# A change to a kernel

A Trainium2 kernel in Tile for eight cores. Each change is traced through the code before it is run; then its result is given, and at the end why.

## The inputs

From the reference program:

~~~python
kernel_name = 'mk_xattn_seq_d2_seqx_r8_ac713a'
~~~

The reference program's inputs, by name, type and shape, before any split over the cores:

~~~text
x: bfloat16 [128, 64, 128]
ctx_512: bfloat16 [128, 64, 64]
fside_BxSxS_0: bfloat16 [128, 64, 64]
L0_xattn_a_ln1_g: bfloat16 [128]
L0_xattn_a_ln1_b: bfloat16 [128]
L0_xattn_a_ln2_g: bfloat16 [64]
L0_xattn_a_ln2_b: bfloat16 [64]
L0_xattn_a_Wq: bfloat16 [128, 128]
L0_xattn_a_bq: bfloat16 [128]
L0_xattn_a_Wk: bfloat16 [64, 128]
L0_xattn_a_bk: bfloat16 [128]
L0_xattn_a_Wv: bfloat16 [64, 128]
L0_xattn_a_bv: bfloat16 [128]
L0_xattn_a_Wo: bfloat16 [128, 128]
L0_xattn_a_bo: bfloat16 [128]
L0_xattn_v_ln1_g: bfloat16 [128]
L0_xattn_v_ln1_b: bfloat16 [128]
L0_xattn_v_ln2_g: bfloat16 [64]
L0_xattn_v_ln2_b: bfloat16 [64]
L0_xattn_v_Wq: bfloat16 [128, 128]
L0_xattn_v_bq: bfloat16 [128]
L0_xattn_v_Wk: bfloat16 [64, 128]
L0_xattn_v_bk: bfloat16 [128]
L0_xattn_v_Wv: bfloat16 [64, 128]
L0_xattn_v_bv: bfloat16 [128]
L0_xattn_v_Wo: bfloat16 [128, 128]
L0_xattn_v_bo: bfloat16 [128]
L0_xattn_ln_g: bfloat16 [128]
L0_xattn_ln_b: bfloat16 [128]
L0_xattn_fc_W: bfloat16 [128, 128]
L0_xattn_fc_b: bfloat16 [128]
L1_xattn_Wq: bfloat16 [128, 128]
L1_xattn_bq: bfloat16 [128]
L1_xattn_Wk: bfloat16 [64, 128]
L1_xattn_bk: bfloat16 [128]
L1_xattn_Wv: bfloat16 [64, 128]
L1_xattn_bv: bfloat16 [128]
L1_xattn_Wo: bfloat16 [128, 128]
L1_xattn_bo: bfloat16 [128]
~~~

## The kernel

This version passes the check below. Lines that stand in the diff are not repeated here, as marked.

~~~python
# ... lines 1 to 4 stand in the diff
OP = mybir.AluOpType
AX = mybir.AxisListType
G = 2
EPS = 1e-5
SCALE = 128.0 ** -0.5
def input_shard_spec():
    a = ("core_a", "core_b", "hbm")
    return {"x": (a, None, None), "ctx_512": (a, None, None), "fside_BxSxS_0": (a, None, None)}
def kernel(tc, ins, outs):
    nc = tc.nc
    pe, act, dve, pool, sp = nc.tensor, nc.scalar, nc.vector, nc.gpsimd, nc.sync
    L0 = lambda n: ins["L0_xattn_" + n]
    L1 = lambda n: ins["L1_xattn_" + n]
    col = lambda ap: ap[:].rearrange("(p o) -> p o", o=1)
    act.preload_act_table_set("natural_log_exp_and_others")
    with (
        tc.sbuf_pool(name="sb", bufs=1) as sb,
        tc.psum_pool(name="po", bufs=1) as po,
        tc.psum_pool(name="pst", bufs=1) as pst,
        tc.psum_pool(name="ps", bufs=4) as ps,
    ):
        cnt = [0]
        def S(shape, dt=BF, name=None):
            cnt[0] += 1
            return sb.tile(shape, dt, name="%s_%d" % (name or "t", cnt[0]))
        def PS(dt=F32):
            cnt[0] += 1
            return ps.tile([128, 512 if dt == F32 else 1024], dt, name="ps%d" % cnt[0], tag="rot")
        xs = [S([128, 4, 128], name="x") for _ in range(G)]
        cf = [S([128, 8, 64], name="cf") for _ in range(G)]
        c1 = [S([128, 4, 64], name="c1") for _ in range(G)]
        wq = [S([128, 128], name="wq") for _ in range(2)]
        wo = [S([128, 128], name="wo") for _ in range(2)]
        wk, wv = S([128, 128], name="wk"), S([128, 128], name="wv")
        fcw, wq1, wo1 = S([128, 128], name="fcw"), S([128, 128], name="wq1"), S([128, 128], name="wo1")
        wk1, wv1 = S([64, 128], name="wk1"), S([64, 128], name="wv1")
        V = {}
        for n in ("g2", "b2", "g1a", "g1v", "b1a", "b1v", "bqa", "bqv", "bva", "bvv", "boa", "bov", "fcb", "lng", "lnb",
                  "q1", "v1", "o1"):
            V[n] = S([128, 1], name=n)
        xv = ins["x"][:, :, :].rearrange("b s d -> (b s) d")
        def load_x(e, g):
            e.dma_start(out=xs[g][:], in_=xv[512 * g:512 * g + 512, :].rearrange("(p t) d -> p t d", t=4))
        def load_a(e, g):
            e.dma_start(out=cf[g][0:64], in_=ins["ctx_512"][8 * g:8 * g + 8, :, :].rearrange("b k c -> k b c"))
        def load_v(e, g):
            e.dma_start(out=cf[g][64:128], in_=ins["fside_BxSxS_0"][8 * g:8 * g + 8, :, :].rearrange("b k c -> k b c"))
        def load_c1(e, g):
            e.dma_start(out=c1[g][64:128], in_=ins["ctx_512"][8 * g + 4:8 * g + 8, :, :].rearrange("b k c -> k b c"))
        def ld(e, dst, src):
            e.dma_start(out=dst, in_=src)
        ident = S([128, 128], name="ident")
        pool.memset(ident[:], 0.0)
        pool.affine_select(out=ident[:], in_=ident[:], compare_op=OP.not_equal, fill=1.0, base=0,
                           pattern=[[-1, 128]], channel_multiplier=1)
        b2d = S([128, 2], name="b2d")
        dve.memset(b2d[:], 0.0)
        load_x(sp, 0)
        load_a(act, 0)
        load_v(sp, 0)
        ld(act, wk[0:64], L0("a_Wk")[:, :])
        ld(sp, wk[64:128], L0("v_Wk")[:, :])
        ld(pool, V["g2"][0:64], col(L0("a_ln2_g")))
        ld(pool, V["g2"][64:128], col(L0("v_ln2_g")))
        ld(sp, wq[0][:], L0("a_Wq")[:, :])
        ld(sp, wq[1][:], L0("v_Wq")[:, :])
        ld(pool, V["g1a"][:], col(L0("a_ln1_g")))
        ld(pool, V["g1v"][:], col(L0("v_ln1_g")))
        ld(pool, V["b1a"][:], col(L0("a_ln1_b")))
        ld(pool, V["b1v"][:], col(L0("v_ln1_b")))
        ld(pool, V["bqa"][:], col(L0("a_bq")))
        ld(pool, V["bqv"][:], col(L0("v_bq")))
        load_x(sp, 1)
        load_a(sp, 1)
        load_v(sp, 1)
        ld(sp, wv[0:64], L0("a_Wv")[:, :])
        ld(sp, wv[64:128], L0("v_Wv")[:, :])
        ld(sp, wo[0][:], L0("a_Wo")[:, :])
        ld(sp, wo[1][:], L0("v_Wo")[:, :])
        ld(pool, b2d[0:64, 0:1], col(L0("a_ln2_b")))
        ld(pool, b2d[64:128, 1:2], col(L0("v_ln2_b")))
        ld(pool, V["bva"][:], col(L0("a_bv")))
        ld(pool, V["bvv"][:], col(L0("v_bv")))
        ld(pool, V["boa"][:], col(L0("a_bo")))
        ld(pool, V["bov"][:], col(L0("v_bo")))
        ld(sp, wq1[:], L1("Wq")[:, :])
        ld(sp, wk1[:], L1("Wk")[:, :])
        ld(sp, fcw[:], L0("fc_W")[:, :])
        ld(pool, V["lng"][:], col(L0("ln_g")))
        ld(pool, V["lnb"][:], col(L0("ln_b")))
        ld(pool, V["fcb"][:], col(L0("fc_b")))
        ld(pool, V["q1"][:], col(L1("bq")))
        ld(sp, wv1[:], L1("Wv")[:, :])
        ld(sp, wo1[:], L1("Wo")[:, :])
        load_c1(sp, 0)
        load_c1(sp, 1)
        ld(pool, V["v1"][:], col(L1("bv")))
        ld(pool, V["o1"][:], col(L1("bo")))
        eps = S([128, 1], F32, name="eps")
        dve.memset(eps[:], EPS)
        ones = S([128, 128], name="onesbd")
        dve.memset(ones[:], 0.0)
        dve.memset(ones[0:64, 0:64], 1.0)
        dve.memset(ones[64:128, 64:128], 1.0)
        cen = S([128, 128], name="cen")
        dve.memset(cen[:], 0.0)
        dve.memset(cen[0:64, 0:64], -1.0 / 64)
        dve.memset(cen[64:128, 64:128], -1.0 / 64)
# ... lines 113 to 333 stand in the diff
            pc4 = pc[:].rearrange("p (h j q) -> p h j q", h=2, j=4)
            for h in range(2):
                for j in range(4):
                    for i in range(2):
                        mm(pc4[HS[i], h, j], ch[HS[i], j, h, :], eT[HS[i], h, j, :])
# ... lines 339 to 400 stand in the diff
            for j in range(4):
                mm(pc[0:64, 64 * j:64 * j + 64], cf[g][0:64, j, :], eT[0:64, j, :])
                mm(pc[64:128, 64 * j:64 * j + 64], c1[g][64:128, j, :], eT[64:128, j, :])
# ... lines 404 to 432 stand in the diff
~~~

## The check

Each version is built for the chip and then run in the instruction-level simulator with its race detector on. The run must end, and the outputs must be finite and agree with the reference within bounds. A version can fail by a data race, a semaphore race, a deadlock, NaN or inf, wrong values, a read of memory that it has not written, or a refusal by the build. The simulator fills memory that was never written with NaN and refuses most reads of bytes that still belong to an earlier tile. Tile gives a tile its slot at its first write; tiles of one tag take their slots in the order in which the code first writes them, while other ready work may be reordered; a deadlock over slots is found when the kernel is built.

## Change 1, to the kernel above

~~~diff
--- before.py
+++ after.py
@@ -1,4 +1,5 @@
 from concourse import mybir
+from concourse.libnrt import PhysicalAddress, get_dma_mask_from_physical, logical_to_physical_core_id
 BF = mybir.dt.bfloat16
 F32 = mybir.dt.float32
 AF = mybir.ActivationFunctionType
@@ -113,221 +114,275 @@
         dve.tensor_tensor(cen[:], cen[:], ident[:], op=OP.add)
         sel = S([8, 8, 64], name="sel")
         dve.tensor_copy(sel[:], ident[0:8, 0:8].unsqueeze(2).to_broadcast([8, 8, 64]))
-        sel0 = S([2, 2, 128], name="sel0")
-        dve.tensor_copy(sel0[:], ident[0:2, 0:2].unsqueeze(2).to_broadcast([2, 2, 128]))
+        one = S([1, 128], name="one")
+        dve.memset(one[:], 1.0)
+        cen1 = S([128, 128], name="cen1")
+        dve.tensor_scalar(cen1[:], ident[:], -1.0 / 128, None, op0=OP.add)
         def mm(out, lhsT, rhs, start=True, stop=True, skip=False):
             pe.matmul(out, lhsT=lhsT, rhs=rhs, start=start, stop=stop, skip_group_check=skip)
         def tr(out, in_):
             k = in_.shape[0]
-            p0 = 0
             pe.transpose(out, in_, ident[0:k, 0:k])
-        def rstd(var, shape, name):
-            r = S(shape, F32, name=name)
-            act.activation(r[:], var, AF.Ln, bias=eps[:, 0:1])
-            act.activation(r[:], r[:], AF.Exp, scale=-0.5)
+        D = [dict() for _ in range(G)]
+        W = {}
+        HS = [slice(0, 64), slice(64, 128)]
+        bl = lambda t_, h: t_[:].rearrange("d (t h j pp) -> d h j t pp", t=4, h=2, j=4)[:, h]
+        def rstd(st, m, n, name):
+            d, q, r = S([128, m], F32), S([128, m], F32), S([128, m], F32, name=name)
+            dve.tensor_tensor(d[:], st[:, :, 1], st[:, :, 4], op=OP.subtract)
+            dve.tensor_tensor(q[:], st[:, :, 2], st[:, :, 5], op=OP.add)
+            dve.scalar_tensor_tensor(d[:], d[:], n / 4.0, d[:], op0=OP.mult, op1=OP.mult)
+            dve.tensor_tensor(q[:], q[:], d[:], op=OP.add)
+            act.activation(q[:], q[:], AF.Ln, bias=eps[:, 0:1], scale=1.0 / n)
+            act.activation(r[:], q[:], AF.Exp, scale=-0.5)
             return r
-        D = [dict() for _ in range(G)]
+        def scaled_T(src, r, name):
+            dg = S([128, 4, 128], name="dg")
+            for t in range(4):
+                dve.tensor_scalar(dg[:, t, :], ident[:], r[:, t:t + 1], None, op0=OP.mult)
+            pt = PS()
+            for t in range(4):
+                mm(pt[:, 128 * t:128 * t + 128], src[:, t, :], dg[:, t, :])
+            out = S([128, 512], name=name)
+            act.copy(out[:], pt[:])
+            return out
         def stage_x(g):
             d = D[g]
-            st, mv = S([128, 4, 6], F32), S([128, 4, 2], F32)
+            st = S([128, 4, 6], F32)
             for t in range(4):
                 dve.bn_stats(st[:, t, :], xs[g][:, t, :])
-            for t in range(4):
-                dve.bn_aggr(mv[:, t, :], st[:, t, :])
-            r = rstd(mv[:, :, 1], [128, 4], "rx")
-            xh = S([128, 4, 128], name="xh")
-            for t in range(4):
-                dve.tensor_scalar(xh[:, t, :], xs[g][:, t, :], mv[:, t, 0:1], r[:, t:t + 1], op0=OP.subtract, op1=OP.mult)
-            pt = PS(BF)
-            for t in range(4):
-                tr(pt[:, 128 * t:128 * t + 128], xh[:, t, :])
-            d["xhT"] = S([128, 512], name="xhT")
-            dve.tensor_copy(d["xhT"][:], pt[:, 0:512])
+            yield 0.8
+            r = rstd(st, 4, 128, "rx")
+            yield 0.8
+            d["xhT"] = scaled_T(xs[g], r, "xhT")
+            yield 2.0
+        def stage_xT(g):
+            d = D[g]
             pt = PS(BF)
             for t in range(4):
                 tr(pt[:, 128 * t:128 * t + 128], xs[g][:, t, :])
             d["xT"] = S([128, 512], name="xT")
             act.copy(d["xT"][:], pt[:, 0:512])
+            yield 0
         def stage_c(g):
             d = D[g]
-            st, mv = S([128, 8, 6], F32), S([128, 8, 2], F32)
+            st = S([128, 8, 6], F32)
             for b in range(8):
                 dve.bn_stats(st[:, b, :], cf[g][:, b, :])
-            for b in range(8):
-                dve.bn_aggr(mv[:, b, :], st[:, b, :])
-            r = rstd(mv[:, :, 1], [128, 8], "rc")
+            yield 1.1
+            r = rstd(st, 8, 64, "rc")
+            yield 0.8
             ch = S([128, 4, 2, 64], name="ch")
             d["ch"] = ch
             dve.tensor_tensor(ch[:].rearrange("p j h c -> p h j c"), cf[g][:].rearrange("p (h j) c -> p h j c", h=2),
                               r[:].rearrange("p (h j) -> p h j", h=2).unsqueeze(3).to_broadcast([128, 2, 4, 64]), op=OP.mult)
+            yield 0.7
             pt = PS(BF)
             for j in range(4):
                 tr(pt[:, 128 * j:128 * j + 128], ch[:, j, :, :].rearrange("p h c -> p (h c)"))
             d["chT"] = S([128, 4, 128], name="chT")
             dve.tensor_copy(d["chT"][:].rearrange("p j k -> p (j k)"), pt[:, 0:512])
+            yield 1.0
+        def stage_cT(g):
+            d = D[g]
+            cr = S([64, 4, 2, 64], name="cr")
+            pool.tensor_copy(cr[:], cf[g][0:64].rearrange("p (h j) c -> p j h c", h=2))
             pt = PS(BF)
-            ca = cf[g][0:64].rearrange("p (h j) c -> p j h c", h=2)
-            cr = S([64, 4, 2, 64], name="cr")
-            pool.tensor_copy(cr[:], ca)
             for j in range(4):
                 tr(pt[:, 64 * j:64 * j + 64], cr[:, j, :, :].rearrange("p h c -> p (h c)"))
             d["cT"] = S([128, 4, 64], name="cT")
             act.copy(d["cT"][:].rearrange("p j k -> p (j k)"), pt[:, 0:256])
-        stage_x(0)
-        stage_c(0)
-        pq = PS(BF)
-        for i in range(2):
-            tr(pq[:, 128 * i:128 * i + 128], wq[i][:])
-        wqT = S([128, 2, 128], name="wqT")
-        dve.tensor_copy(wqT[:].rearrange("p a d -> p (a d)"), pq[:, 0:256])
-        wkg = S([128, 128], name="wkg")
-        g2f = S([128, 1], F32, name="g2f")
-        dve.tensor_copy(g2f[:], V["g2"][:])
-        g2s = S([128, 1], F32, name="g2s")
-        dve.tensor_scalar(g2s[:], V["g2"][:], SCALE, None, op0=OP.mult)
-        dve.tensor_scalar(wkg[:], wk[:], g2s[:, 0:1], None, op0=OP.mult)
-        pk = PS()
-        mm(pk[:, 0:128], wkg[:], cen[:])
-        wkc = S([128, 128], name="wkc")
-        dve.tensor_copy(wkc[:], pk[:, 0:128])
-        g1f = S([128, 2], F32, name="g1f")
-        dve.tensor_copy(g1f[:, 0:1], V["g1a"][:])
-        dve.tensor_copy(g1f[:, 1:2], V["g1v"][:])
-        pm = PS()
-        for i in range(2):
-            mm(pm[:, 64 * i:64 * i + 64], wqT[:, i, :], wkc[:, 64 * i:64 * i + 64])
-        mav = S([128, 128], name="mav")
-        for i in range(2):
-            dve.tensor_scalar(mav[:, 64 * i:64 * i + 64], pm[:, 64 * i:64 * i + 64], g1f[:, i:i + 1], None, op0=OP.mult)
-        pb = PS()
-        for i, n in enumerate("av"):
-            mm(pb[:, i:i + 1], wq[i][:], V["b1" + n][:])
-        qb = S([128, 2], name="qb")
-        for i, n in enumerate("av"):
-            dve.tensor_tensor(qb[:, i:i + 1], pb[:, i:i + 1], V["bq" + n][:], op=OP.add)
-        pb = PS()
-        for i in range(2):
-            for h in range(2):
-                mm(pb[64 * h:64 * h + 64, i:i + 1], wkc[:, 64 * i:64 * i + 64], qb[:, i:i + 1])
-        biasP = S([128, 2], F32, name="biasP")
-        dve.tensor_copy(biasP[:], pb[:, 0:2])
-        stage_x(1)
-        stage_c(1)
-        wvg = S([128, 128], name="wvg")
-        dve.tensor_scalar(wvg[:], wv[:], g2f[:, 0:1], None, op0=OP.mult)
-        pk = PS()
-        mm(pk[:, 0:128], wvg[:], cen[:])
-        wvc = S([128, 128], name="wvc")
-        dve.tensor_copy(wvc[:], pk[:, 0:128])
-        pv = PS()
-        for i in range(2):
-            mm(pv[64 * i:64 * i + 64, 0:128], wvc[:, 64 * i:64 * i + 64], wo[i][:])
-        for i in range(2):
-            mm(pv[:, 128 + 64 * i:192 + 64 * i], wo[i][:], wvc[:, 64 * i:64 * i + 64])
-        vo = S([128, 128], name="vo")
-        voT = S([128, 128], name="voT")
-        dve.tensor_copy(vo[:], pv[:, 0:128])
-        act.copy(voT[:], pv[:, 128:256])
-        pb = PS()
-        mm(pb[:, 0:2], wv[:], b2d[:])
-        vb = S([128, 2], name="vb")
-        for i, n in enumerate("av"):
-            dve.tensor_tensor(vb[:, i:i + 1], pb[:, i:i + 1], V["bv" + n][:], op=OP.add)
-        bo2 = S([128, 2], F32, name="bo2")
-        dve.tensor_tensor(bo2[:, 0:1], V["boa"][:], V["bov"][:], op=OP.add)
-        pb = PS()
-        for i in range(2):
-            mm(pb[:, 0:1], wo[i][:], vb[:, i:i + 1], start=i == 0, stop=i == 1)
-        mm(pb[:, 1:2], fcw[:], V["lnb"][:])
-        mm(pb[:, 2:3], wo1[:], V["v1"][:])
-        cc_ = S([128, 2], name="cc")
-        ycol = S([128, 1], name="ycol")
-        cfc = S([128, 1], F32, name="cfc")
-        dve.tensor_tensor(bo2[:, 0:1], pb[:, 0:1], bo2[:, 0:1], op=OP.add)
-        dve.tensor_copy(cc_[:, 0:1], bo2[:, 0:1])
-        dve.tensor_tensor(cfc[:], pb[:, 1:2], V["fcb"][:], op=OP.add)
-        dve.tensor_tensor(ycol[:], cfc[:], bo2[:, 0:1], op=OP.add)
-        dve.tensor_tensor(cfc[:], pb[:, 2:3], cfc[:], op=OP.add)
-        dve.tensor_tensor(cc_[:, 1:2], cfc[:], V["o1"][:], op=OP.add)
-        pr = PS(BF)
-        tr(pr[0:2, 0:128], cc_[:])
-        rows = S([2, 128], name="rows")
-        dve.tensor_copy(rows[:], pr[0:2, 0:128])
-        lngf = S([128, 1], F32, name="lngf")
-        dve.tensor_copy(lngf[:], V["lng"][:])
-        wp = S([128, 128], name="wp")
-        dve.tensor_scalar(wp[:], fcw[:], lngf[:, 0:1], None, op0=OP.mult)
-        pt = PS(BF)
-        tr(pt[:, 0:128], wp[:])
-        tr(pt[:, 128:256], wq1[:])
-        tr(pt[:, 256:320], wk1[:])
-        tr(pt[:, 320:384], wv1[:])
-        wT = S([128, 384], name="wT")
-        act.copy(wT[:], pt[:, 0:384])
-        wk1T = S([128, 2, 64], name="wk1T")
-        for i in range(2):
-            dve.tensor_scalar(wk1T[:, i, :], wT[:, 256:320], SCALE, None, op0=OP.mult)
-        wv1T = S([128, 2, 64], name="wv1T")
-        for i in range(2):
-            dve.tensor_copy(wv1T[:, i, :], wT[:, 320:384])
-        pm1 = PS()
-        mm(pm1[:, 0:64], wT[:, 128:256], wk1T[:, 0, :])
-        m1 = S([128, 64], name="m1")
-        dve.tensor_copy(m1[:], pm1[:, 0:64])
-        mm(pm1[:, 128:256], wv1T[:].rearrange("p a c -> p (a c)"), wo1[:])
-        vo1 = S([128, 128], name="vo1")
-        act.copy(vo1[:], pm1[:, 128:256])
-        pm2 = PS()
-        mm(pm2[:, 0:64], wT[:, 0:128], m1[:])
-        mm(pm2[:, 64:128], voT[:], m1[:])
-        wm1 = S([128, 128], name="wm1")
-        dve.tensor_copy(wm1[:], pm2[:, 0:128])
-        pb = PS()
-        mm(pb[:, 0:1], wq1[:], ycol[:])
-        qb1 = S([128, 1], name="qb1")
-        dve.tensor_tensor(qb1[:], pb[:, 0:1], V["q1"][:], op=OP.add)
-        pb = PS()
-        mm(pb[:, 0:1], wk1T[:].rearrange("p a c -> p (a c)"), qb1[:])
-        bias1 = S([128, 1], F32, name="bias1")
-        dve.tensor_copy(bias1[:], pb[:, 0:1])
-        HS = [slice(0, 64), slice(64, 128)]
-        bl = lambda t_, h: t_[:].rearrange("d (t h j pp) -> d h j t pp", t=4, h=2, j=4)[:, h]
+            yield 0
+        def prep_1():
+            pq = PS(BF)
+            for i in range(2):
+                tr(pq[:, 128 * i:128 * i + 128], wq[i][:])
+            wqT = S([128, 2, 128], name="wqT")
+            act.copy(wqT[:].rearrange("p a d -> p (a d)"), pq[:, 0:256])
+            wkg = S([128, 128], name="wkg")
+            g2s = S([128, 1], F32, name="g2s")
+            dve.tensor_scalar(g2s[:], V["g2"][:], SCALE, None, op0=OP.mult)
+            dve.tensor_scalar(wkg[:], wk[:], g2s[:, 0:1], None, op0=OP.mult)
+            yield 0.3
+            pk = PS()
+            mm(pk[:, 0:128], wkg[:], cen[:])
+            wkc = S([128, 128], name="wkc")
+            dve.tensor_copy(wkc[:], pk[:, 0:128])
+            g1f = S([128, 2], F32, name="g1f")
+            dve.tensor_copy(g1f[:, 0:1], V["g1a"][:])
+            dve.tensor_copy(g1f[:, 1:2], V["g1v"][:])
+            yield 0.6
+            pm = PS()
+            for i in range(2):
+                mm(pm[:, 64 * i:64 * i + 64], wqT[:, i, :], wkc[:, 64 * i:64 * i + 64])
+            mg = S([128, 128], name="mg")
+            for i in range(2):
+                dve.tensor_scalar(mg[:, 64 * i:64 * i + 64], pm[:, 64 * i:64 * i + 64], g1f[:, i:i + 1], None, op0=OP.mult)
+            yield 0.6
+            pm = PS()
+            mm(pm[:, 0:128], cen1[:], mg[:])
+            W["mav"] = S([128, 128], name="mav")
+            dve.tensor_copy(W["mav"][:], pm[:, 0:128])
+            yield 0.2
+            pb = PS()
+            for i, n in enumerate("av"):
+                mm(pb[:, i:i + 1], wq[i][:], V["b1" + n][:])
+            qb = S([128, 2], name="qb")
+            for i, n in enumerate("av"):
+                dve.tensor_tensor(qb[:, i:i + 1], pb[:, i:i + 1], V["bq" + n][:], op=OP.add)
+            yield 0.5
+            pb = PS()
+            for i in range(2):
+                for h in range(2):
+                    mm(pb[64 * h:64 * h + 64, i:i + 1], wkc[:, 64 * i:64 * i + 64], qb[:, i:i + 1])
+            W["biasP"] = S([128, 2], F32, name="biasP")
+            dve.tensor_copy(W["biasP"][:], pb[:, 0:2])
+            yield 0
+        def prep_2():
+            g2f = S([128, 1], F32, name="g2f")
+            dve.tensor_copy(g2f[:], V["g2"][:])
+            wvg = S([128, 128], name="wvg")
+            dve.tensor_scalar(wvg[:], wv[:], g2f[:, 0:1], None, op0=OP.mult)
+            yield 0.3
+            pk = PS()
+            mm(pk[:, 0:128], wvg[:], cen[:])
+            wvc = S([128, 128], name="wvc")
+            act.copy(wvc[:], pk[:, 0:128])
+            yield 0.6
+            pv = PS()
+            for i in range(2):
+                mm(pv[64 * i:64 * i + 64, 0:128], wvc[:, 64 * i:64 * i + 64], wo[i][:])
+            for i in range(2):
+                mm(pv[:, 128 + 64 * i:192 + 64 * i], wo[i][:], wvc[:, 64 * i:64 * i + 64])
+            vv = S([128, 256], name="vo")
+            act.copy(vv[:], pv[:, 0:256])
+            W["vo"], W["voT"] = vv[:, 0:128], vv[:, 128:256]
+            yield 0.6
+            pb = PS()
+            mm(pb[:, 0:2], wv[:], b2d[:])
+            vb = S([128, 2], name="vb")
+            for i, n in enumerate("av"):
+                dve.tensor_tensor(vb[:, i:i + 1], pb[:, i:i + 1], V["bv" + n][:], op=OP.add)
+            bo2 = S([128, 2], F32, name="bo2")
+            dve.tensor_tensor(bo2[:, 0:1], V["boa"][:], V["bov"][:], op=OP.add)
+            yield 0.6
+            pb = PS()
+            for i in range(2):
+                mm(pb[:, 0:1], wo[i][:], vb[:, i:i + 1], start=i == 0, stop=i == 1)
+            W["c0"] = S([128, 1], F32, name="c0")
+            cb = S([128, 1], name="c0b")
+            dve.tensor_tensor(W["c0"][:], pb[:, 0:1], bo2[:, 0:1], op=OP.add)
+            dve.tensor_copy(cb[:], W["c0"][:])
+            yield 0.5
+            pr = PS(BF)
+            tr(pr[0:1, 0:128], cb[:])
+            W["row0"] = S([1, 128], name="row0")
+            dve.tensor_copy(W["row0"][:], pr[0:1, 0:128])
+            yield 0
+        def prep_3():
+            lngf = S([128, 1], F32, name="lngf")
+            dve.tensor_copy(lngf[:], V["lng"][:])
+            wg = S([128, 128], name="wg")
+            dve.tensor_scalar(wg[:], fcw[:], lngf[:, 0:1], None, op0=OP.mult)
+            yield 0.3
+            pw = PS()
+            mm(pw[:, 0:128], cen1[:], wg[:])
+            mm(pw[:, 128:256], wg[:], cen1[:])
+            wpp = S([128, 256], name="wpp")
+            act.copy(wpp[:], pw[:, 0:256])
+            W["wp"] = wpp[:, 0:128]
+            wpT = wpp[:, 128:256]
+            pt = PS(BF)
+            tr(pt[:, 0:128], wq1[:])
+            tr(pt[:, 128:192], wk1[:])
+            tr(pt[:, 192:256], wv1[:])
+            wT = S([128, 256], name="wT")
+            act.copy(wT[:], pt[:, 0:256])
+            yield 0.8
+            wk1T = S([128, 2, 64], name="wk1T")
+            dve.tensor_scalar(wk1T[:], wT[:, 128:192].unsqueeze(1).to_broadcast([128, 2, 64]), SCALE, None, op0=OP.mult)
+            wv1T = S([128, 2, 64], name="wv1T")
+            dve.tensor_copy(wv1T[:], wT[:, 192:256].unsqueeze(1).to_broadcast([128, 2, 64]))
+            pm1 = PS()
+            mm(pm1[:, 0:64], wT[:, 0:128], wk1T[:, 0, :])
+            mm(pm1[:, 64:192], wv1T[:].rearrange("p a c -> p (a c)"), wo1[:])
+            mvo = S([128, 192], name="mvo")
+            act.copy(mvo[:], pm1[:, 0:192])
+            W["m1"], W["vo1"] = mvo[:, 0:64], mvo[:, 64:192]
+            yield 0.8
+            pm2 = PS()
+            mm(pm2[:, 0:64], wpT, W["m1"])
+            mm(pm2[:, 64:128], W["voT"], W["m1"])
+            W["wm1"] = S([128, 128], name="wm1")
+            act.copy(W["wm1"][:], pm2[:, 0:128])
+            yield 0.5
+            pb = PS()
+            mm(pb[:, 1:2], fcw[:], V["lnb"][:])
+            mm(pb[:, 2:3], wo1[:], V["v1"][:])
+            ycol = S([128, 1], name="ycol")
+            cfc = S([128, 1], F32, name="cfc")
+            dve.tensor_tensor(cfc[:], pb[:, 1:2], V["fcb"][:], op=OP.add)
+            dve.tensor_tensor(ycol[:], cfc[:], W["c0"][:], op=OP.add)
+            dve.tensor_tensor(cfc[:], pb[:, 2:3], cfc[:], op=OP.add)
+            cb = S([128, 1], name="c1b")
+            dve.tensor_tensor(cb[:], cfc[:], V["o1"][:], op=OP.add)
+            yield 0.5
+            pr = PS(BF)
+            tr(pr[0:1, 0:128], cb[:])
+            W["row1"] = S([1, 128], name="row1")
+            dve.tensor_copy(W["row1"][:], pr[0:1, 0:128])
+            pb = PS()
+            mm(pb[:, 0:1], wq1[:], ycol[:])
+            qb1 = S([128, 1], name="qb1")
+            dve.tensor_tensor(qb1[:], pb[:, 0:1], V["q1"][:], op=OP.add)
+            yield 0.4
+            pb = PS()
+            mm(pb[:, 0:1], wk1T[:].rearrange("p a c -> p (a c)"), qb1[:])
+            W["bias1"] = S([128, 1], F32, name="bias1")
+            dve.tensor_copy(W["bias1"][:], pb[:, 0:1])
+            yield 0
         def stage_0(g):
             d = D[g]
             chT, ch = d["chT"], d["ch"]
-            pp = PS()
-            pp4 = pp[:].rearrange("p (a j q) -> p a j q", a=2, j=4)
-            for i in range(2):
-                for h in range(2):
-                    mm(pp4[HS[h], i].rearrange("p j (t u) -> p j t u", t=4), mav[:, HS[i]], bl(d["xhT"], h))
-            pT = S([128, 2, 4, 64], name="pT")
-            act.activation(pT[:, 0].rearrange("p j q -> p (j q)"), pp[:, 0:256], AF.Identity, bias=biasP[:, 0:1])
-            dve.tensor_scalar(pT[:, 1].rearrange("p j q -> p (j q)"), pp[:, 256:512], biasP[:, 1:2], None, op0=OP.add)
+            pT = [S([128, 4, 64], name="pT%d" % i) for i in range(2)]
+            for i in range(2):
+                pp = PS()
+                pp3 = pp[:, 0:256].rearrange("p (j t u) -> p j t u", j=4, t=4)
+                for h in range(2):
+                    mm(pp3[HS[h]], W["mav"][:, HS[i]], bl(d["xhT"], h))
+                if i == 0:
+                    act.activation(pT[i][:].rearrange("p j q -> p (j q)"), pp[:, 0:256], AF.Identity, bias=W["biasP"][:, 0:1])
+                else:
+                    dve.tensor_scalar(pT[i][:].rearrange("p j q -> p (j q)"), pp[:, 0:256], W["biasP"][:, 1:2], None, op0=OP.add)
+            yield 1.1
             sS = PS()
             s4 = sS[:].rearrange("p (j a k) -> p j a k", j=4, a=2)
-            for j in range(4):
-                for i in range(2):
+            for i in range(2):
+                for j in range(4):
                     for h in range(2):
-                        mm(s4[HS[h], j, i], pT[HS[h], i, j, :], chT[HS[h], j, HS[i]])
+                        mm(s4[HS[h], j, i], pT[i][HS[h], j, :], chT[HS[h], j, HS[i]])
+            cnt[0] += 1
+            sT = pst.tile([128, 2, 512], F32, name="sT%d" % cnt[0], tag="st")
+            sT4 = [sT[:, h, 0:256].rearrange("p (j q) -> p j q", j=4) for h in range(2)]
+            for i in range(2):
+                for j in range(4):
+                    for h in range(2):
+                        mm(sT4[h][HS[i], j], chT[HS[h], j, HS[i]], pT[i][HS[h], j, :], start=j == 0, stop=False, skip=True)
+            yield 0.6
             nm = S([128, 8], name="nm")
             dve.tensor_reduce(nm[:], sS[:].rearrange("p (m k) -> p m k", k=64), axis=AX.X, op=OP.max, negate=True)
             pn = PS(BF)
             tr(pn[0:8, 0:128], nm[:])
             nmT = S([8, 128], name="nmT")
             dve.tensor_copy(nmT[:], pn[0:8, 0:128])
-            cnt[0] += 1
-            sT = pst.tile([128, 2, 512], F32, name="sT%d" % cnt[0], tag="st")
+            yield 1.2
             for h in range(2):
-                s3 = sT[:, h, 0:256].rearrange("p (j q) -> p j q", j=4)
-                first = True
                 for j in range(4):
-                    for i in range(2):
-                        mm(s3[HS[i], j], chT[HS[h], j, HS[i]], pT[HS[h], i, j, :], start=j == 0, stop=False, skip=True)
-                for j in range(4):
-                    mm(s3[:, j], sel[:, 2 * j:2 * j + 2, :].rearrange("p a k -> p (a k)"), nmT[:, HS[h]], start=False,
+                    mm(sT4[h][:, j], sel[:, 2 * j:2 * j + 2, :].rearrange("p a k -> p (a k)"), nmT[:, HS[h]], start=False,
                        stop=True, skip=True)
             eT = S([128, 2, 4, 64], name="eT")
             act.activation(eT[:].rearrange("p h j q -> p h (j q)"), sT[:, :, 0:256], AF.Exp)
+            yield 1.2
             pz = PS()
             mm(pz[:], ones[:], eT[:].rearrange("p h j q -> p (h j q)"))
             pc = PS()
@@ -339,62 +394,66 @@
             rz = S([128, 512], F32, name="rz")
             act.activation(rz[:], pz[:], AF.Ln)
             act.activation(rz[:], rz[:], AF.Exp, scale=-1.0)
+            yield 1.9
             cT = S([128, 512], name="ctxT")
             d["ctxT"] = cT
             for h in range(2):
                 dve.tensor_tensor(bl(cT, h), pc4[:, h].rearrange("p j (t u) -> p j t u", t=4),
                                   rz[:].rearrange("p (h j t u) -> p h j t u", h=2, j=4, t=4)[:, h], op=OP.mult)
+            yield 0.7
             cnt[0] += 1
             O = po.tile([128, 512], F32, name="O%d" % cnt[0])
             d["O"] = O
             mm(O[:], ident[:], xs[g][:].rearrange("p t d -> p (t d)"), start=True, stop=False, skip=True)
-            mm(O[:].rearrange("p (t d) -> p t d", t=4), sel0[:, 0, :], rows[:].unsqueeze(1).to_broadcast([2, 4, 128]), start=False, stop=False, skip=True)
-            for t in range(4):
-                mm(O[:, 128 * t:128 * t + 128], cT[:, 128 * t:128 * t + 128], vo[:], start=False, stop=True, skip=True)
-            st, mv = S([128, 4, 6], F32), S([128, 4, 2], F32)
+            mm(O[:].rearrange("p (t d) -> p t d", t=4), one[:], W["row0"][:].unsqueeze(1).to_broadcast([1, 4, 128]),
+               start=False, stop=False, skip=True)
+            for t in range(4):
+                mm(O[:, 128 * t:128 * t + 128], cT[:, 128 * t:128 * t + 128], W["vo"], start=False, stop=True, skip=True)
+            yield 0.6
+            st = S([128, 4, 6], F32)
+            ob = S([128, 4, 128], name="ob")
+            act.copy(ob[:].rearrange("p t d -> p (t d)"), O[:])
             for t in range(4):
                 dve.bn_stats(st[:, t, :], O[:, 128 * t:128 * t + 128])
-            for t in range(4):
-                dve.bn_aggr(mv[:, t, :], st[:, t, :])
-            r = rstd(mv[:, :, 1], [128, 4], "ro")
-            oh = S([128, 4, 128], name="oh")
-            for t in range(4):
-                dve.tensor_scalar(oh[:, t, :], O[:, 128 * t:128 * t + 128], mv[:, t, 0:1], r[:, t:t + 1], op0=OP.subtract, op1=OP.mult)
-            pt = PS(BF)
-            for t in range(4):
-                tr(pt[:, 128 * t:128 * t + 128], oh[:, t, :])
-            d["ohT"] = S([128, 512], name="ohT")
-            dve.tensor_copy(d["ohT"][:], pt[:, 0:512])
+            yield 1.2
+            r = rstd(st, 4, 128, "ro")
+            yield 0.8
+            d["ohT"] = scaled_T(ob, r, "ohT")
+            yield 1.8
         def stage_1(g, mine):
             d = D[g]
             O, cT = d["O"], d["cT"]
             pp = PS()
             pp3 = pp[:, 0:256].rearrange("p (j t u) -> p j t u", j=4, t=4)
-            for n, (w, src) in enumerate(((m1[:], d["xT"]), (wm1[:, 64:128], d["ctxT"]), (wm1[:, 0:64], d["ohT"]))):
+            for n, (w, src) in enumerate(((W["m1"], d["xT"]), (W["wm1"][:, 64:128], d["ctxT"]), (W["wm1"][:, 0:64], d["ohT"]))):
                 for h in range(2):
                     mm(pp3[HS[h]], w, bl(src, h), start=n == 0, stop=n == 2, skip=True)
             pT = S([128, 4, 64], name="p1T")
-            act.activation(pT[:].rearrange("p j q -> p (j q)"), pp[:, 0:256], AF.Identity, bias=bias1[:, 0:1])
+            act.activation(pT[:].rearrange("p j q -> p (j q)"), pp[:, 0:256], AF.Identity, bias=W["bias1"][:, 0:1])
+            yield 1.0
             sS = PS()
             for j in range(4):
                 for h in range(2):
                     mm(sS[HS[h], 64 * j:64 * j + 64], pT[HS[h], j, :], cT[HS[h], j, :])
+            sT = PS()
+            s3 = sT[:, 0:256].rearrange("p (j q) -> p j q", j=4)
+            for j in range(4):
+                for h in range(2):
+                    mm(s3[HS[h], j], cT[HS[h], j, :], pT[HS[h], j, :], start=j == 0, stop=False, skip=True)
             nm = S([128, 4], name="nm1")
             dve.tensor_reduce(nm[:], sS[:, 0:256].rearrange("p (m k) -> p m k", k=64), axis=AX.X, op=OP.max, negate=True)
+            yield 1.0
             pn = PS(BF)
             tr(pn[0:4, 0:128], nm[:])
             nmT = S([4, 128], name="nm1T")
             dve.tensor_copy(nmT[:], pn[0:4, 0:128])
-            sT = PS()
-            s3 = sT[:, 0:256].rearrange("p (j q) -> p j q", j=4)
-            for j in range(4):
-                for h in range(2):
-                    mm(s3[HS[h], j], cT[HS[h], j, :], pT[HS[h], j, :], start=j == 0, stop=False, skip=True)
+            yield 0.6
             for j in range(4):
                 for h in range(2):
                     mm(s3[HS[h], j], sel[0:4, j, :], nmT[:, HS[h]], start=False, stop=True, skip=True)
             eT = S([128, 4, 64], name="e1T")
             act.activation(eT[:].rearrange("p j q -> p (j q)"), sT[:, 0:256], AF.Exp)
+            yield 1.0
             pz = PS()
             mm(pz[:, 0:256], ones[:], eT[:].rearrange("p j q -> p (j q)"))
             pc = PS()
@@ -404,29 +463,58 @@
             rz = S([128, 256], F32, name="rz1")
             act.activation(rz[:], pz[:, 0:256], AF.Ln)
             act.activation(rz[:], rz[:], AF.Exp, scale=-1.0)
+            for t in range(4):
+                mm(O[:, 128 * t:128 * t + 128], d["ohT"][:, 128 * t:128 * t + 128], W["wp"], start=False, stop=False, skip=True)
+            mm(O[:].rearrange("p (t d) -> p t d", t=4), one[:], W["row1"][:].unsqueeze(1).to_broadcast([1, 4, 128]),
+               start=False, stop=False, skip=True)
+            yield 1.3
             c1T = S([128, 4, 4, 16], name="ctx1T")
             dve.tensor_tensor(c1T[:].rearrange("p t j u -> p j t u"), pc[:, 0:256].rearrange("p (j t u) -> p j t u", j=4, t=4),
                               rz[:].rearrange("p (j t u) -> p j t u", j=4, t=4), op=OP.mult)
             for t in range(4):
-                mm(O[:, 128 * t:128 * t + 128], d["ohT"][:, 128 * t:128 * t + 128], wp[:], start=False, stop=False, skip=True)
-            mm(O[:].rearrange("p (t d) -> p t d", t=4), sel0[:, 1, :], rows[:].unsqueeze(1).to_broadcast([2, 4, 128]), start=False, stop=False, skip=True)
-            for t in range(4):
-                for h in range(2):
-                    mm(O[HS[h], 128 * t:128 * t + 128], c1T[HS[h], t].rearrange("p j u -> p (j u)"), vo1[HS[h], :],
+                for h in range(2):
+                    mm(O[HS[h], 128 * t:128 * t + 128], c1T[HS[h], t].rearrange("p j u -> p (j u)"), W["vo1"][HS[h], :],
                        start=False, stop=True, skip=True)
-            dve.tensor_copy(mine[:, 0:256], O[:, 0:256])
-            act.copy(mine[:, 256:512], O[:, 256:512])
+            yield 1.0
+            act.copy(mine[:], O[:])
+            yield 0.6
         ov = outs[0][:, :, :].rearrange("b s d -> (b s) d").rearrange("(r g p t) d -> g p r (t d)", r=8, g=2, p=128)
         mine = [S([128, 512], name="mine") for _ in range(G)]
         every = [S([128, 8, 512], name="every") for _ in range(G)]
+        def weave(*streams):
+            live = [[t0, n, s] for n, (t0, s) in enumerate(streams)]
+            while live:
+                e = min(live)
+                try:
+                    e[0] += next(e[2])
+                except StopIteration:
+                    live.remove(e)
+        def chain(*gens):
+            for gen in gens:
+                yield from gen()
+        weave((0.0, stage_x(0)), (0.3, prep_1()), (1.0, stage_c(0)))
+        weave((0.0, chain(lambda: stage_0(0), lambda: stage_1(0, mine[0]))),
+              (-0.5, chain(lambda: stage_x(1), lambda: stage_c(1), lambda: stage_0(1), lambda: stage_1(1, mine[1]))),
+              (0.5, chain(prep_2, prep_3)),
+              (6.0, chain(lambda: stage_cT(0), lambda: stage_xT(0))),
+              (9.0, chain(lambda: stage_cT(1), lambda: stage_xT(1))))
         for g in range(G):
-            stage_0(g)
-        for g in range(G):
-            stage_1(g, mine[g])
+            pool.memset(every[g][:, :, 0:2], 0.0)
         with tc.collective(replica_groups=[list(range(8))], shared_outs=[every[0][:], every[1][:]], sems=2) as cc:
-            for g in range(G):
-                cc.remote_dma_broadcast_einops(every[g][:], mine[g][:], remote_sem=cc.sems[g], repeat="R p f -> S p R f")
-            for g in range(G):
-                cc.wait_inc(cc.sems[g], 16, acquire=[every[g][:]])
+            for arm in tc.SwitchCoreId([mybir.EngineType.Pool], n=256):
+                rank = arm.logical % 8
+                to = logical_to_physical_core_id(arm.logical - rank, arm.node_id_4, trn_type="TRN2")
+                pa = PhysicalAddress.from_phys(to)
+                for g in range(G):
+                    cc.remote_dma(every[g][:, rank, :], mine[g][:], remote_sem=cc.sems[g],
+                                  dma_engine_mask=get_dma_mask_from_physical(arm.pa.phys, to),
+                                  pid=pa.pnc, routing_id=pa.rid)
+                if rank == 0:
+                    inc = 0
+                    for r in range(8):
+                        src = logical_to_physical_core_id(arm.logical + r, arm.node_id_4, trn_type="TRN2")
+                        inc += bin(get_dma_mask_from_physical(src, to)).count("1")
+                    for g in range(G):
+                        cc.wait_inc(cc.sems[g], inc, acquire=[every[g][:]])
         for g in range(G):
             sp.dma_start(out=ov[g], in_=every[g][:])
~~~

### Trace

1. Hunks in order.
 - Import hunk: adds `PhysicalAddress`, `get_dma_mask_from_physical` and `logical_to_physical_core_id`.
 - Setup: `sel0` becomes `one` [1,128], and `cen1` = ident − 1/128 appears.
 - `rstd` is rebuilt from raw `bn_stats` fields, and `scaled_T` transposes and scales through PE.
 - Stages and preparation become generators with `yield`; results pass through `W` and `D`.
 - `stage_0`: two `pp` tiles, earlier `sT`, `row0`, `ob`. `stage_1`: earlier `sT`, earlier `wp` and `row1` additions, one copy into `mine`.
 - Tail: `weave`/`chain`, memsets of `every[g][:, :, 0:2]`, and the broadcast replaced by `remote_dma` into rank 0, with `wait_inc` only under `if rank == 0`.

2. Mathematics of `rstd`. `d` is field 1 minus field 4 and `q` is field 2 plus field 5; `d` becomes d·(n/4)·d. If the fields are count, mean and summed squared deviation for two halves, the total is q + d²·n/4, and `scale=1.0 / n` with `bias=eps` inside Ln gives variance plus eps. For n=128 the factor is 32, for n=64 it is 16. The Trainium skill does not say what the six fields hold; with that layout the formula is right.

3. Is the mean still removed? `scaled_T` forms `src.T @ diag(r)` without subtraction. The TensorE matmul is lhsT.T @ rhs, so `mm(pm[:, 0:128], cen1[:], mg[:])` gives cen1·mg, since `cen1` is symmetric. `mm(pw[:, 0:128], cen1[:], wg[:])` gives cen1·wg, and the second product with `wg` as lhsT gives its transpose. All consumers of `xhT` and `ohT` use `W["mav"]`, `W["wp"]` or `wm1[:, 0:64]`, all centred on the input side. The values agree apart from rounding.

4. Are names in `W` filled before use? In the second weave `stage_0(0)` runs segments at 0, 1.1, 1.7, 2.9, 4.1, 6.0, 6.7, 7.3, 8.5, 9.3, and reaches `stage_1(0)` at 11.1. `prep_2` starts at 0.5; `vo` is set at 1.4, `c0` at 2.6, `row0` at 3.1. `prep_3` follows at 3.1, then 3.4, 4.2, 5.0, 5.5, 6.0 (`row1`) and 6.4 (`bias1`). The `O` segment at 6.7 finds `row0` and `vo`. `cT` and `xT` of g=0 are set at 6.0. For g=1, `stage_0(1)` begins at 6.7 and `stage_1(1)` at 17.8, while its `cT`/`xT` come at 9.0. `mav` and `biasP` are complete after the first weave. No name is missing.

5. PSUM space: two `O` tiles use 2 banks, `sT` [128,2,512] fp32 uses 2, and `rot` uses 4. That is 8 banks.

6. Can the rotation lock? A `rot` tile matters only if its release needs a later `rot` tile. `sT` of `stage_1` is such a tile: it waits for `pn`. At most two exist, one per g, leaving two slots for `pn` and others. `sS` is freed by its reduce alone, and `pz` by Ln without `pc`. The single `st` slot: `sT` of g=0 is traced through Exp by 2.9, and g=1's first write comes after 6.7. No cycle follows.

7. Accumulation bits. In `stage_0` the new order is i, j, h with `start=j == 0`. Trip i=0, j=0, h=0 clears bank 0 on partitions 0–63; i=1, j=0, h=0 clears partitions 64–127 of that bank. These are disjoint quadrants, so the i=0 sums survive. The `sel` matmuls then add with `start=False`. For `sT`, row half h writes bank h, so opposite row halves do not meet there. In `sS`, h selects different output quadrants. `O` starts once, with `ident`, and later additions all use `start=False`. `act.copy(ob...)` and `bn_stats` read one bank from two engines, and Tile serialises same-bank pairs.

8. Operand legality: `row0` is [1,128], broadcast to [1,4,128], against `one` [1,128]; K is 1 on both. `bo2` column 1 is unwritten but only column 0 is read. `pc4`/`rz` supplies one PSUM input. The `tr(pr[0:1, 0:128], cb[:])` types match in bf16.

9. The collective on rank 0. The eight senders each write `every[g][:, rank, :]`, at `to` = logical − rank, the group's first core. The sender's mask is `get_dma_mask_from_physical(arm.pa.phys, to)`; the waiter sums the same function over r=0..7. If each engine in the mask adds one, the counts match whatever the mask. Each g has its own semaphore. The local memset comes before the collective, and `every` is in `shared_outs`. The bodies of these calls are not printed; nothing visible makes a mismatch.

10. The collective on ranks 1 to 7. Take rank 3: it issues its two sends to rank 0 and skips the `if rank == 0` block. Who writes rank 3's own `every`? The removed broadcast did so, from all eight peers. Now every `remote_dma` targets `to`, which is rank 0 for every arm. The only local write is `pool.memset(every[g][:, :, 0:2], 0.0)`: 2 of 512 columns in each of 8 blocks.

11. Does a later line skip the read there? The last lines are `for g in range(G): sp.dma_start(out=ov[g], in_=every[g][:])`, outside the switch and without a rank test. On rank 3 this reads 8×512 elements per partition, of which 8×2 were written; 8×510 hold the NaN fill. The first g and the last g do not differ. Rank 7 is the same. The memset is enough to give the tile a slot, but does not fill the bytes. The read of unwritten bytes is certain on seven cores, and those NaN go to their outputs.

12. Could it still be accepted? Only if outputs and reads of cores other than rank 0 are ignored; no printed line says so.

13. Weighing: the reworked arithmetic, the weave order, the banks and rank 0's count show no fault. The first expected failure is the unguarded store of `every` on ranks 1 to 7, which reads never-written SBUF; the same defect would otherwise appear as NaN in the output. The forecast is a refused read of unwritten memory, with doubt about whether only rank 0 is judged.

Verdict before the run: it reads memory that it has not written, or goes out of bounds (chance of passing: 35 in 100).

### Result

The version read memory that it had not written, or went out of bounds.

~~~text
concourse.bass_interp.WorkerFailure: Worker process crashed during simulation: 4 (exit code 1)
Worker 4 raised RuntimeError: Attempt to read data for sbuf tensor every_46_209 (id: 50) accessed memory that's partially uninitialized
~~~

## Trying a fix

Steps 10 and 11 found this: on worker 4, `every_46_209` is the `every` tile that the final store reads, though every send targets rank 0. The broadcast supplies all 512 columns on each rank, where a wider memset would store zeros as results.

~~~diff
--- before.py
+++ after.py
@@ -499,22 +499,9 @@
               (6.0, chain(lambda: stage_cT(0), lambda: stage_xT(0))),
               (9.0, chain(lambda: stage_cT(1), lambda: stage_xT(1))))
-        for g in range(G):
-            pool.memset(every[g][:, :, 0:2], 0.0)
         with tc.collective(replica_groups=[list(range(8))], shared_outs=[every[0][:], every[1][:]], sems=2) as cc:
-            for arm in tc.SwitchCoreId([mybir.EngineType.Pool], n=256):
-                rank = arm.logical % 8
-                to = logical_to_physical_core_id(arm.logical - rank, arm.node_id_4, trn_type="TRN2")
-                pa = PhysicalAddress.from_phys(to)
-                for g in range(G):
-                    cc.remote_dma(every[g][:, rank, :], mine[g][:], remote_sem=cc.sems[g],
-                                  dma_engine_mask=get_dma_mask_from_physical(arm.pa.phys, to),
-                                  pid=pa.pnc, routing_id=pa.rid)
-                if rank == 0:
-                    inc = 0
-                    for r in range(8):
-                        src = logical_to_physical_core_id(arm.logical + r, arm.node_id_4, trn_type="TRN2")
-                        inc += bin(get_dma_mask_from_physical(src, to)).count("1")
-                    for g in range(G):
-                        cc.wait_inc(cc.sems[g], inc, acquire=[every[g][:]])
+            for g in range(G):
+                cc.remote_dma_broadcast_einops(every[g][:], mine[g][:], remote_sem=cc.sems[g], repeat="R p f -> S p R f")
+            for g in range(G):
+                cc.wait_inc(cc.sems[g], 16, acquire=[every[g][:]])
         for g in range(G):
             sp.dma_start(out=ov[g], in_=every[g][:])
~~~

Each of eight senders fills its block on all eight ranks and adds 2 to the semaphore of that g, so the count is 16 and the store waits for a full tile. The reworked arithmetic, the weave and the eight PSUM banks stay as they are. The remaining risk is a numerical or race fault in them that the refused read hid; the trace found none, so a pass is likely. Chance of passing: 85 in 100.

The patched version passed the check.

The run confirms that with `every` filled on every rank the check passes; the patched version was not run on a chip. The patch cures the fault by restoring the broadcast, and gives up the gather into rank 0 with its masks and counts. The reworked arithmetic and the weave stay. Dropping the partial memset was not tested alone, nor does the run show whether outputs of ranks 1 to 7 are compared.

## Why change 1 failed

The rule is the check's: a store such as this one may not read SBUF bytes never written. It decides the case because `sp.dma_start(out=ov[g], in_=every[g][:])` has no rank test. Before the change, `cc.remote_dma_broadcast_einops` filled the tile on all eight cores, and `acquire=[every[g][:]]` made the store wait for it.

On a chip (not run) ranks 1 to 7 of the failing version would store leftover SBUF bytes in all but the memset columns, while rank 0's blocks come from the eight sends. The Q7 memset and the sends do not change that. The refusal is the checker's, but the results on those ranks would be meaningless wherever they are used.

The trace in hindsight. The real cause was reached. Steps 10 and 11 decided it, and their account of the sends and of the unguarded store holds.

One statement in step 11 is false: "those NaN go to their outputs". The read itself was refused, so nothing from it reached an output.

Step 12's doubt is settled in part: reads are checked on cores other than rank 0, as worker 4 shows. Whether their outputs are compared stays open, since the patched version gives every rank full data.

Step 2 rested on a guess at the `bn_stats` fields. The patched version keeps that arithmetic and passes, which bears it out in the simulator. Step 9 assumed one count per engine in the mask; the patched version removes those sends and counts, so its pass says nothing of them.

Step 7 is too broad where it says that opposite row halves do not meet in `sT`: that holds for the `chT` products alone, since the `sel` matmuls contract over partitions 0 to 7 and write both banks. The patched version keeps this too, so it has no part in the failure.

To carry over. When a broadcast is replaced by sends to a single core, check on every other core who writes the receive buffer before any read that stands outside the rank test, and count the bytes that a placeholder memset really covers.
